# A change to a kernel

A Trainium2 kernel in raw Bass for eight cores. Each change is traced through the code before it is run; then its result is given, and at the end why.

## The inputs

The reference program's inputs, by name, type and shape, before any split over the cores:

~~~text
L0_attn_hidden_states: float32 [4, 512, 512]
L0_attn_Wq: float32 [512, 512]
L0_attn_Wkv: float32 [512, 32]
L0_attn_Wo: float32 [512, 512]
L0_ffn_route_w: float32 [8, 512]
L0_ffn_A: float32 [8, 16, 512]
L0_ffn_Bw: float32 [8, 512, 16]
L1_attn_w_qkv: float32 [1536, 512]
L1_attn_b_qkv: float32 [1536]
L1_attn_w_out: float32 [512, 512]
L1_attn_b_out: float32 [512]
L1_ffn_W_base: float32 [512, 512]
L1_ffn_b_base: float32 [512]
L1_ffn_lora_A: float32 [16, 8, 512]
L1_ffn_lora_B: float32 [16, 512, 8]
L1_ffn_router_W: float32 [16, 512]
L1_ffn_router_b: float32 [16]
L1_ffn_domain_prior: float32 [16]
L1_ffn_active: int32 [4]
~~~

## The kernel

This version passes the check below. Parts that the changes do not touch are left out, as marked.

~~~python
from contextlib import ExitStack
import numpy as np
import concourse.bass as bass
from concourse import mybir
F32 = mybir.dt.float32
F32R = mybir.dt.float32r
BF16 = mybir.dt.bfloat16
I32 = mybir.dt.int32
ALU = mybir.AluOpType
ACT = mybir.ActivationFunctionType
AX = mybir.AxisListType
CORES = 8
P = 128
BATCH, SEQ, D = 4, 512, 512
SHARERS = CORES // BATCH
KC = D // P
QT = SEQ // P
OWN = P // SHARERS
OWN_SEQ = SEQ // SHARERS
OT = OWN_SEQ // P
HEADS, HD = 32, 16
# ... lines 22 to 29 left out
UH = 4
UNITS = HEADS // UH
CH = P // HD
CHUNKS = HEADS // CH
STACKS = 5
PARTS = 3
# ... lines 36 to 38 left out
USED = MAX0 + PARTS
V0 = 64
KV_COLS = V0 + HD
GATED = E0 * R0 + E0
PICKED = Z1 + A1
# ... lines 44 to 55 left out
    at = {g: iter(steps) for g in "AB"}
# ... lines 57 to 63 left out
class Attention:
    def __init__(self, tag, own_k, width, groups, half, pieces, done_with, first, alone, buffers, views=None):
        self.first, self.alone, self.buffers = first, alone, buffers
        self.tag, self.own_k, self.width, self.half = tag, own_k, width, half
        self.queries = width * QT
        self.rows = self.queries // P
# ... lines 70 to 80 left out
        self.at = {item: i for i, item in enumerate(order)}
        self.max_at = {item: i for i, item in enumerate(x for x in order if x[0] == "A")}
    def keys(self, g):
        qt = self.groups[g][0]
        return (qt + 1) * P * (QT // self.rows)
ATT0 = Attention(
    "m_", False, P,
    [(0, (0, 1, 2, 3)), (1, (0, 1)), (1, (2, 3))] + [(qt, (j,)) for qt in (2, 3) for j in range(UH)], 5,
    [(0, (0, 1)), (0, (2, 3)), (1, (1, 2)), (1, (3,)), (2, (2, 3)), (3, (3,))], (2, 4, 5, 6), 4, 3, 3)
ATT1 = Attention(
    "h_", True, OWN,
    [(0, (0, 1)), (0, (2, 3))] + [(1, (j,)) for j in range(UH)], 4,
    [(kt, (0, 1, 2, 3)) for kt in range(QT)],
    (1, 2, 3, 4), 6, 4, 2, (2, 2, 4, 4))
def macaron(nc, w, out):
# ... lines 96 to 108 left out
    with ctx:
        x = sb("x", [P, QT, D])
        act_high, act_low = split("act", [P, KC, SEQ])
        ident, identb = sb("ident", [P, P]), sb("identb", [P, P], BF16)
# ... lines 113 to 120 left out
        w_b1 = sb("w_b1", [Z1 + 1, D])
        gate_b = sb("gate_b", [P, A1])
        b_qk1 = sb("b_qk1", [P, 2 * CHUNKS])
        b_o1 = sb("b_o1", [P, D])
        b_v1 = sb("b_v1", [P, CHUNKS])
        sums = sb("sums", [P, 2, SEQ // HD])
        neg_max = sb("neg_max", [P, QT, UH])
        nm_parts = sb("nm_parts", [P, PARTS * UH * QT], BF16)
        nm_rest = sb("nm_rest", [P, QT, UH])
        nm_rows = sb("nm_rows", [PARTS * UH * QT, P], BF16)
        key_parts = sb("key_parts", [1, 3, SEQ], BF16)
        slope, slope_rest = sb("slope", [HEADS, 2, HD]), sb("slope_rest", [HEADS, 1])
        slope_parts = sb("slope_parts", [HEADS, PARTS], BF16)
        rest = sb("rest", [P, SEQ])
        number8 = sb("number8", [P, E0])
        mx, pick = sb("mx", [P, QT]), sb("pick", [P, QT])
        hit, gate = sb("hit", [P, QT, E0]), sb("gate", [P, QT, E0])
# ... lines 138 to 140 left out
        def shared(first, then):
            made = []
            sizes = [sum((2 if t == BF16 else 4) * int(np.prod(s[1:])) for _, s, t in each) for each in (first, then)]
            with ExitStack() as c:
                made.append([sb(n, s, t, c) for n, s, t in first])
            with ExitStack() as c:
                made.append([sb(n, s, t, c) for n, s, t in then])
            sb(first[0][0] + "_place", [P, max(sizes) // 4])
            return made
        def pair(name, shape):
            return [(name + "_high", shape, F32R), (name + "_low", shape, F32R)]
        full = [P, KC, D]
        (w_ar0, w_b0), (x_own,) = shared([("w_ar0", [P, KC, GATED], F32), ("w_b0", [P, D], F32)],
# ... lines 154 to 160 stand in the diff
        (key_rows, v_first, vv0, k_parts0, slope_rows), (vv1,) = shared(
            [("key_rows", [4, SEQ], F32), ("v_first", [KV_COLS, SEQ], F32), ("vv0", [P, QT, HD, 2], F32),
             ("k_parts0", [HD, TERMS, SEQ], BF16), ("slope_rows", [HEADS, TERMS, SEQ], BF16)],
            [("vv1", [P, QT, HEADS, HD, 2], F32)])
        (q0, kv0, o0), kv1 = shared([("w_q0", full, F32), ("w_kv0", [P, KC, KV_COLS], F32), ("w_o0", full, F32)],
                                    pair("w_v1", full) + pair("w_k1", full))
        w_v1, w_k1 = kv1[0:2], kv1[2:4]
        half_w = [P, KC, D // 2]
        first, then = shared(
            pair("w_q0", full) + pair("w_kv0", [P, KC, KV_COLS])
            + [("Qs0", [USED, STACKS, UH, SEQ], BF16)] + pair("w_o0", full)
            + [("staged", half_w, F32)] + pair("cut", half_w),
            pair("w_base", full) + [("gap", [P, D + P], F32)]
            + [("Qs1", [USED, STACKS, UH, OWN_SEQ], BF16), ("Ks1", [USED, STACKS, UH, SEQ], BF16)] + pair("w_q1", full))
# ... lines 175 to 183 left out
        (lora_a, lora_b), (o_raw,) = shared([("lora_a", [P, D], F32), ("lora_b", [P, D], F32)], [("o_raw", [P, 2, SEQ], F32)])
        (rout,), (wzT,) = shared([("rout", [E1, D], F32)], [("wzT", [Z1 + 1, QT, P], F32)])
# ... lines 186 to 188 left out
        Y = [ps(f"Y{t}", [P, 512]) for t in range(QT)]
        pS = [ps(f"S{i}", [P, 2, 512]) for i in range(2)]
        Z = [pS[t // 2][:, t % 2, :] for t in range(QT)]
        turning, pO = Y[0:3], Y[3]
        slope_dram = dram("slope_terms", (TERMS, HEADS, SEQ), BF16)
        inv_dram = {"m_": dram("inv0", (CHUNKS, CH, SEQ)), "h_": dram("inv1", (CHUNKS, CH, OWN_SEQ))}
        cut_dram = {n: dram(n + "_cut", (2, P, KC, D)) for n in ("w_q1", "w_o1")}
# ... lines 196 to 207 left out
        ln_names = "s_ln xhat xt_ready xt_high "
        F = {"a_": sems("ab_", ln_names + "up_done s_gate wh_done wt_ready wt_done y_ready x_done"),
             "c_": sems("cd_", ln_names + "xt_low z_ready s_gate s_mix lg_done ex_done wz_done wt_ready wt_done y_ready x_done"),
             "p_": sems("pq_", ln_names + "xt_low v_ready v_done")}
        F.update({"b_": F["a_"], "d_": F["c_"], "q_": F["p_"]})
        def nth(tag, t):
            return t + 1 + (QT if tag in ("b_", "d_", "q_") else 0)
# ... lines 215 to 221 stand in the diff
            AT[at.tag] = s
        HEAD0 = [("Q", 0), ("K", 0)] + [("Q", c) for c in range(1, CHUNKS)]
        HEAD1 = [(kind, c) for c in range(CHUNKS) for kind in "KQ"]
        BANKS0 = [Z[0], Z[3], Z[1], Z[2], Y[3]]
        BANKS1 = [Z[0], Z[2], Z[1], Z[3], Y[3], Z[2], Z[3], Y[3]]
        BANK_BEFORE1 = {5: 1, 6: 3, 7: 4}
        START = steps_of("a_", FFN0) + steps_of("p_", ("ln", "T"))
# ... lines 229 to 233 left out
        def tile_of(t):
            return slice(t * P, (t + 1) * P)
        def x_of(tag):
            return x_own if tag == "d_" else x
        def head_items(at):
            return HEAD1 if at.own_k else HEAD0
        def head_bank(at, i):
            return (BANKS1 if at.own_k else BANKS0)[i]
        Q_TERMS, K_TERMS = ((0, 3, 5), (1, 4), (2,)), ((0, 1, 2), (3, 4), (5,))
        def term_slots(at, kind, c):
            if not at.own_k and kind == "K":
                return k_parts0
            parts = q_parts0 if not at.own_k else q_parts1 if kind == "Q" else k_parts1
            return parts[:, TERMS * (c % at.buffers):TERMS * (c % at.buffers + 1)]
        def term(at, kind, c, i):
            return term_slots(at, kind, c)[:, i, 0:at.queries if kind == "Q" else SEQ]
# ... lines 250 to 252 left out
        def scores_view(at, i):
            kt, members = at.pieces[i]
            buf, wide = pS[i % 2], at.queries - kt * at.width
            if not at.own_k:
# ... lines 257 to 261 left out
        def probs_of(at, kt, members):
            if not at.own_k:
                return probs[kt % 2][:, (members[0] - kt) * UH * P:(members[-1] + 1 - kt) * UH * P].rearrange("p (b w) -> p b w", w=UH * P)
            wide = at.queries - kt * at.width
            view = probs[kt % 2][:, 0:UH * wide].rearrange("p (j w) -> p j w", w=wide)
            each = at.views[kt]
            return view if each == len(members) else view.rearrange("p (i j) w -> p i j w", j=each)
        def probs_for(at, kt, j):
            wide = at.queries - kt * at.width
            if at.own_k:
                return probs[kt % 2][:, j * wide:(j + 1) * wide]
            return probs[kt % 2][:, 0:UH * wide].rearrange("p (b j w) -> p b j w", j=UH, w=P)[:, :, j, :]
# ... lines 274 to 279 left out
        def stack_loaded(eng, at, n):
            eng.wait_ge(AT[at.tag]["slopes_in"], 16)
            eng.wait_ge(AT[at.tag]["loaded"][n % STACKS], (UH + n // STACKS * (UH + 1)) * 16)
            if at.own_k:
                eng.wait_ge(AT[at.tag]["keys_loaded"][n % STACKS], (n // STACKS + 1) * UH * 16)
# ... lines 285 to 290 left out
        def load_heads(eng, at, n, kind, stack, out_sem):
            for j in range(UH):
                slots = term_slots(at, kind, n // 2)
                eng.dma_start(stack[0:SLOPE0, n % STACKS, j, :], slots[(n % 2) * UH + j::CH]).then_inc(out_sem, 16)
        def queries(at, n):
            return (Qs1 if at.own_k else Qs0)[:, n % STACKS]
        def keys(at, n, j, rows, cols):
            return Ks1[0:rows, n % STACKS, j, cols] if at.own_k else k_all[0:rows, cols]
        with nc.Block() as block:
            @block.tensor
            def _(pe):
                def products(dst, factors, start=True, stop=True):
                    for i, (a, b) in enumerate(factors):
                        last = pe.matmul(dst, a, b, start=start and i == 0, stop=stop and i == len(factors) - 1)
                    return last
# ... lines 306 to 311 left out
                def act_cols(cols):
                    return lambda k: (act_high[:, k, cols], act_low[:, k, cols])
                def keep_busy(count):
                    for _ in range(count):
                        pe.matmul(Z[3].rearrange("p (k q) -> p k q", q=P), identb[:],
                                  identb[:].unsqueeze(1).broadcast_to([P, 512 // P, P]), start=True, stop=True)
                def turn_rows(tag, t):
                    s = F[tag]
                    keep_busy(BUSY.get((tag, "T", t), 0))
                    pe.wait_ge(s["xhat"], nth(tag, t))
                    for k in range(KC):
                        last = pe.transpose(Y[t][:, k * P:(k + 1) * P], xhat[:, t, k * P:(k + 1) * P], ident[:])
                    last.then_inc(s["xt_ready"], 1)
                def up(tag, t):
# ... lines 326 to 329 left out
                    products(Y[t][:, 0:GATED], [(xT[:, k, tile_of(t)], w_ar0[:, k, :]) for k in range(KC)]
                             ).then_inc(s["up_done"], 1)
                def turn_gated(tag, t):
                    s = F[tag]
                    pe.wait_ge(s["wh_done"], nth(tag, t))
                    pe.transpose(Y[t][:, 0:P], wh[:, t, :], ident[:]).then_inc(s["wt_ready"], 1)
# ... lines 336 to 352 left out
                def turn_mixed(tag, t):
                    s = F[tag]
                    pe.wait_ge(s["wz_done"], nth(tag, t))
                    pe.transpose(Z[t][0:Z1, 0:P], wz[:, t, :], ident[:]).then_inc(s["wt_ready"], 1)
# ... lines 357 to 360 left out
                def values_of_tile(tag, t):
# ... lines 362 to 366 left out
                    products(Y[t][:], thrice(act_cols(tile_of(t)), lambda k: (w_v1[0][:, k, :], w_v1[1][:, k, :]))
                             ).then_inc(s["v_ready"], 1)
                def output(at, t, chunks):
                    s, weights = AT[at.tag], w_o1 if at.own_k else w_o0
                    pe.wait_ge(s["norm_done"], chunks[-1] + 1 + (t if chunks[-1] == CHUNKS - 1 else 0))
                    if chunks[0] == 0:
                        if t == QT - 1:
                            pe.wait_ge(s["o_done"], UNITS)
                        if t == 0:
                            for item in at.items[-TURNS:]:
                                item_read(pe, at, item)
                            if at.own_k:
                                pe.wait_ge(cut_in["w_o1"], 2 * KC * 16)
                            else:
                                pe.wait_ge(high0, 3)
                                pe.wait_ge(low0, 2 + CHUNKS)
                    last = products(Y[t][:], thrice(act_cols(tile_of(t)), lambda k: (weights[0][:, k, :], weights[1][:, k, :]), chunks),
                                    start=chunks[0] == 0, stop=chunks[-1] == CHUNKS - 1)
                    if chunks[-1] == CHUNKS - 1:
                        last.then_inc(s["out_done"], 1)
                run = {"T": turn_rows, "up": up, "down": down, "z": low_rank, "base": base, "experts": experts, "V": values_of_tile}
                def step(tag, name, tiles):
                    for t in tiles:
                        if name == "turn":
                            (turn_gated if tag in ("a_", "b_") else turn_mixed)(tag, t)
                        elif name == "out":
                            output(ATT0 if tag == "m_" else ATT1, t, range(CHUNKS - 1, CHUNKS))
                        elif name in run:
                            run[name](tag, t)
                def project(at, i, kind, c, tokens=slice(0, SEQ)):
                    s = AT[at.tag]
                    cols = slice(c * P, (c + 1) * P)
                    if not at.own_k:
                        weights = w_kv0 if kind == "K" else w_q0
                        cols = slice(0, KV_COLS) if kind == "K" else cols
                    else:
                        weights = w_k1 if kind == "K" else w_q1
                    if at.own_k and kind == "Q":
                        moving = lambda k: tuple(a[:, k, :].rearrange("p (t q) -> p t q", q=P)[:, :, 0:OWN] for a in (act_high, act_low))
                        tokens = slice(0, at.queries)
                    else:
                        moving = lambda k: (act_high[:, k, tokens], act_low[:, k, tokens])
                    if at.own_k and i in BANK_BEFORE1:
                        pe.wait_ge(s["rest_done"], BANK_BEFORE1[i] + 1)
                    last = products(head_bank(at, i)[0:cols.stop - cols.start, tokens],
                                    thrice(lambda k: (weights[0][:, k, cols], weights[1][:, k, cols]), moving))
                    if tokens.stop == (at.queries if kind == "Q" else SEQ):
                        last.then_inc(s["proj"], 1)
                def max_scores(at, n, lo, hi):
                    s = AT[at.tag]
                    for g in range(lo, hi):
# ... lines 418 to 423 left out
                        wide, mask = at.keys(g), causal_own if at.own_k else causal
                        masked = SHARERS * P if at.own_k else P
                        view = turning[at.at[item] % 3][:, 0:len(heads) * wide].rearrange("p (h k) -> p h k", k=wide)
                        for i, j in enumerate(heads):
                            pe.matmul(view[:, i, :], queries(at, n)[0:MAX0, j, tile_of(qt)],
                                      keys(at, n, j, MAX0, slice(0, wide)), start=i == 0, stop=False)
                        pe.matmul(view[:, :, wide - masked:wide], identb[:],
                                  mask[:].unsqueeze(1).broadcast_to([P, len(heads), masked]),
                                  start=False, stop=True).then_inc(s["ready"], 1)
                def max_rows(at, n):
# ... lines 434 to 436 left out
                    rows = PARTS * UH * at.rows
                    pe.matmul(turning[at.at[item] % TURNS][0:rows, 0:P], nm_parts[:, 0:rows], identb[:], start=True, stop=True
                              ).then_inc(s["ready"], 1)
                def scores(at, n, i):
# ... lines 441 to 446 left out
                    if at.own_k:
                        each, wide = at.views[kt], at.queries - kt * at.width
                        for a in range(0, len(members), each):
                            bank = pS[i % 2][:, a // each, 0:each * wide].rearrange("p (j w) -> p j w", w=wide)
                            for b in range(each):
                                j = members[a + b]
                                pe.matmul(bank[:, b, :], keys(at, n, j, USED, tile_of(kt)), queries(at, n)[:, j, kt * at.width:at.queries],
                                          start=b == 0, stop=False)
                            last = pe.matmul(bank[:, :, 0:at.width], identb[:],
                                             causal_t[:, 0:at.width].unsqueeze(1).broadcast_to([P, each, at.width]),
                                             start=False, stop=True)
                    else:
                        for b, qt in enumerate(members):
                            bank = pS[i % 2][:, b, :].rearrange("p (j w) -> p j w", w=P)
                            last = pe.matmul(bank, keys(at, n, 0, USED, tile_of(kt)), queries(at, n)[:, :, tile_of(qt)],
                                             start=True, stop=qt != kt)
                            if qt == kt:
                                last = pe.matmul(bank, identb[:], causal_t[:].unsqueeze(1).broadcast_to([P, UH, P]), start=False, stop=True)
                    last.then_inc(s["s_ready"], 1)
                def values(at, n, kt):
# ... lines 467 to 470 left out
                    if kt == 0 and n == 0:
                        pe.wait_ge(s["rest_done"], len(head_items(at)))
                    for j in range(UH):
                        v = (vv1[:, kt, n * UH + j] if at.own_k else vv0[:, kt]).rearrange("p d s -> p (d s)")
                        last = pe.matmul(pO[32 * j:32 * (j + 1), kt * at.width:at.queries], v, probs_for(at, kt, j),
                                         start=kt == 0, stop=kt == QT - 1)
                    last.then_inc(s["pv_done"], 1)
# ... lines 478 to 487 stand in the diff
                    max_scores(at, 1, 0, at.half)
                    for n in range(UNITS):
                        ahead, after = n + 1 < UNITS, n + 2 < UNITS
                        two = NP - QT
                        scores(at, n, 0)
                        if n == 0:
                            pe.wait_ge(s["rest_done"], len(head_items(at)) - 1)
                            if not at.own_k:
                                pe.wait_ge(s["v_read"], 1)
# ... lines 497 to 524 left out
                            max_scores(at, n + 2, 2, at.half)
                        if not ahead:
                            for t in range(2, at.rows - 1):
                                output(at, t, range(EARLY))
                        values(at, n, 3)
                    pe.wait_ge(s["exp_done"], UNITS * NP)
                    gather(at, UNITS - 2)
                    for t in range(at.rows):
# ... lines 533 to 538 stand in the diff
                        pe.matmul(Y[0][:, k * PICKED:k * PICKED + Z1], lora_a[:, k * P:(k + 1) * P],
                                  sel_er[:].rearrange("p a r -> p (a r)"), start=k == 0, stop=True, skip_group_check=True)
                        last = pe.matmul(Y[0][:, k * PICKED + Z1:(k + 1) * PICKED], rout[:, k * P:(k + 1) * P], sel_e16[:],
                                         start=False, stop=True, skip_group_check=True)
                    last.then_inc(picked, 1)
                    pe.matmul(Y[1][0:Z1, :], sel_er[:].rearrange("p a r -> p (a r)"), lora_b[:], start=True, stop=True).then_inc(picked, 1)
                    pe.matmul(Y[2][:, 0:A1], bias_bc[:], sel_e16[:], start=True, stop=True).then_inc(picked, 1)
                def project_group(tiles):
# ... lines 547 to 564 left out
                pe.wait_ge(low0, 1 + CHUNKS)
# ... lines 566 to 568 left out
                pe.wait_ge(s["v_in"], 1)
                for t in range(QT):
                    last = pe.transpose(Z[3][:, t * HD:(t + 1) * HD],
                                        v_first[V0:KV_COLS, tile_of(t)], ident[V0:KV_COLS, V0:KV_COLS])
                last.then_inc(s["v_ready"], 1)
                pe.wait_ge(s["kv_in"], 16)
# ... lines 575 to 594 left out
                for i, (kind, c) in enumerate(HEAD1):
# ... lines 596 to 603 left out
                    project(ATT1, i, kind, c, slice(first_half.stop, SEQ) if i in EARLY_KEYS else slice(0, SEQ))
# ... lines 605 to 608 left out
            def _(act):
                def take_rows(tag, t):
                    s = F[tag]
                    act.wait_ge(s["xt_ready"], nth(tag, t))
                    act.copy((xT if tag in ("a_", "b_") else act_high)[:, :, tile_of(t)],
                             Y[t][:].rearrange("p (k q) -> p k q", k=KC)).then_inc(s["xt_high"], 1)
                def take_turned(tag, t):
                    s = F[tag]
                    act.wait_ge(s["wt_ready"], nth(tag, t))
                    if tag in ("a_", "b_"):
                        act.copy(whT[:, t, :], Y[t][:, 0:P]).then_inc(s["wt_done"], 1)
                    else:
                        act.copy(wzT[0:Z1, t, :], Z[t][0:Z1, 0:P]).then_inc(s["wt_done"], 1)
                def take_values(tag, t):
                    s = F[tag]
                    act.wait_ge(s["v_ready"], t + 1)
                    act.copy(vv1[:, t, :, :, 0], Y[t][:].rearrange("p (h d) -> p h d", h=HEADS)).then_inc(s["v_done"], 1)
# ... lines 626 to 635 left out
                def high(at, i):
                    s, (kind, c) = AT[at.tag], head_items(at)[i]
                    rows, wide = slice(0, HD if kind == "K" and not at.own_k else P), at.queries if kind == "Q" else SEQ
                    act.wait_ge(s["proj"], i + 1)
                    if c >= at.buffers:
                        for n in (2 * (c - at.buffers), 2 * (c - at.buffers) + 1):
                            if kind == "Q":
                                act.wait_ge(s["loaded"][n], UH * 16)
                            else:
                                act.wait_ge(s["keys_loaded"][n], UH * 16)
                    dst, src = term(at, kind, c, (Q_TERMS if kind == "Q" else K_TERMS)[0][0]), head_bank(at, i)[rows, 0:wide]
                    if at.own_k:
                        col = c + (CHUNKS if kind == "K" else 0)
                        act.activation(dst, src, ACT.Identity, bias=b_qk1[:, col:col + 1]).then_inc(s["hi_done"], 1)
                    else:
                        act.copy(dst, src).then_inc(s["hi_done"], 1)
                def high_again(at, i):
# ... lines 653 to 655 left out
                    act.copy(again(at, kind, c), h.unsqueeze(1).broadcast_to([h.shape[0], 2, h.shape[1]]))
                def middle(at, i):
# ... lines 658 to 660 left out
                    act.copy(m, rest[0:m.shape[0], 0:m.shape[1]]).then_inc(s["mid_done"], 1)
                def middle_again(at, i):
# ... lines 663 to 665 left out
                    act.copy(term(at, kind, c, two), term(at, kind, c, one)).then_inc(s["again_done"], 1)
                def take_picked():
                    act.wait_ge(picked, 1)
                    act.copy(w_z1[0][:].rearrange("p k m -> p (k m)"), Y[0][:, 0:KC * PICKED]).then_inc(pick_read, 1)
                    act.wait_ge(picked, 2)
                    act.copy(w_b1[0:Z1, :], Y[1][0:Z1, :]).then_inc(pick_read, 1)
                    act.wait_ge(picked, 3)
                    act.copy(gate_b[:], Y[2][:, 0:A1]).then_inc(pick_read, 1)
                def copy_max(at, n):
# ... lines 675 to 678 left out
                    rows = PARTS * UH * at.rows
                    act.copy(nm_rows[0:rows, :], turning[at.at[("M", n)] % TURNS][0:rows, 0:P]).then_inc(s["rows_out"], 1)
# ... lines 681 to 687 left out
                def units(at):
                    s, NP = AT[at.tag], len(at.pieces)
                    for n in range(UNITS):
                        for i in range(NP - 2):
                            exps(at, n, i)
                        if n + 1 < UNITS:
                            copy_max(at, n + 1)
                        exps(at, n, NP - 2)
                        exps(at, n, NP - 1)
                        if n >= 2:
# ... lines 698 to 703 stand in the diff
                        for i, (m, (h, _)) in enumerate(((kv0, w_kv0), (q0, w_q0))):
                            act.wait_ge(got_raw0[i], 16)
                            act.copy(h[:], m[:]).then_inc(high0, 1)
                    if tag == "select":
                        act.wait_ge(s_pick, 1)
                        act.activation(lprior[:], prior[:], ACT.Ln).then_inc(prior_log, 1)
                s = AT["m_"]
# ... lines 711 to 717 left out
                act.copy(v_first[V0:KV_COLS, :], head_bank(ATT0, 1)[V0:KV_COLS, :]).then_inc(s["v_in"], 1)
# ... lines 719 to 748 left out
            def _(dve):
                V_SCALE = (1024.0 / 27.0) ** 2
                LN = 9
                def norm(tag, tiles):
                    s, G = F[tag], len(tiles)
                    base = (nth(tag, tiles[0]) - 1) * LN
                    def each(i, op):
                        for j, t in enumerate(tiles):
# ... lines 757 to 759 left out
                    def statistics(t, v, y, a):
                        if tag == "a_":
                            dve.wait_ge(got_x[t], 16)
                        elif tag in ("b_", "d_"):
                            dve.wait_ge(AT["m_" if tag == "b_" else "h_"]["x_done"], t + 1)
                        else:
                            before = {"p_": "a_", "c_": "b_", "q_": "c_"}[tag]
                            dve.wait_ge(F[before]["x_done"], nth(before, t))
# ... lines 768 to 770 left out
                    each(2, lambda t, v, y, a: dve.tensor_scalar(v, mean_var[:, t, 1:2], EPS, V_SCALE, ALU.add, ALU.mult))
                    each(3, lambda t, v, y, a: dve.tensor_scalar(y.bitcast(I32), v.bitcast(I32), -0.5, RSQRT_MAGIC + SIGN_BIT,
                                                                 ALU.mult, ALU.add))
                    each(4, lambda t, v, y, a: dve.scalar_tensor_tensor(a, y, v, y, ALU.mult, ALU.mult))
                    each(5, lambda t, v, y, a: dve.scalar_tensor_tensor(a, a, -10.0 / 3.0, a, ALU.add, ALU.mult))
                    each(6, lambda t, v, y, a: dve.scalar_tensor_tensor(y, a, 5.0, y, ALU.add, ALU.mult))
                    each(7, lambda t, v, y, a: dve.scalar_tensor_tensor(a, y, v, y, ALU.mult, ALU.mult))
                    each(8, lambda t, v, y, a: dve.scalar_tensor_tensor(y, a, -64.0 / 3.0, y, ALU.add, ALU.mult))
                    for j, t in enumerate(tiles):
                        dve.wait_ge(s["s_ln"], base + (LN - 1) * G + j + 1)
                        dve.tensor_scalar(xhat[:, t, :], x_of(tag)[:, t, :], mean_var[:, t, 0:1], ln_y[:, t:t + 1],
                                          ALU.subtract, ALU.mult).then_inc(s["xhat"], 1)
                def low_rows(tag, tiles):
# ... lines 784 to 786 left out
                    for t in tiles:
                        dve.wait_ge(s["xt_high"], nth(tag, t))
                        dve.tensor_tensor(act_low[:, :, tile_of(t)], Y[t][:].rearrange("p (k q) -> p k q", k=KC),
                                          act_high[:, :, tile_of(t)].bitcast(F32), ALU.subtract).then_inc(s["xt_low"], 1)
                def route(tag, tiles):
                    s, G = F[tag], len(tiles)
                    base = 4 * (nth(tag, tiles[0]) - 1)
                    def each(i, op):
                        for j, t in enumerate(tiles):
# ... lines 796 to 801 left out
                    each(1, lambda t, lo, m, p: dve.scalar_tensor_tensor(hit[:, t, :], lo, m, number8[:], ALU.is_ge, ALU.mult))
                    each(2, lambda t, lo, m, p: dve.tensor_reduce(p, hit[:, t, :], AX.X, ALU.min))
                    each(3, lambda t, lo, m, p: dve.tensor_scalar(gate[:, t, :], number8[:], p, m, ALU.is_equal, ALU.mult))
                    each(4, lambda t, lo, m, p: dve.tensor_tensor(wh[:, t, :].rearrange("p (e r) -> p e r", e=E0),
                                                                  Y[t][:, 0:E0 * R0].rearrange("p (e r) -> p e r", e=E0),
                                                                  gate[:, t, :].unsqueeze(2).broadcast_to([P, E0, R0]), ALU.mult))
                def add_half(tag, tiles):
                    s = F[tag]
                    for t in tiles:
                        xt = x_of(tag)[:, t, :]
                        dve.wait_ge(s["y_ready"], nth(tag, t))
                        dve.scalar_tensor_tensor(xt, Y[t][:], 0.5, xt, ALU.mult, ALU.add).then_inc(s["x_done"], 1)
                def logits(tag, tiles):
                    s = F[tag]
                    for t in tiles:
                        dve.wait_ge(s["z_ready"], nth(tag, t))
                        dve.tensor_tensor(lg[:, t, :], Z[t][:, Z1:PICKED], gate_b[:], ALU.add).then_inc(s["s_gate"], 1)
# ... lines 819 to 821 left out
                def mix(tag, tiles):
                    s, G = F[tag], len(tiles)
                    base = 2 * (nth(tag, tiles[0]) - 1)
                    for t in tiles:
                        dve.wait_ge(s["ex_done"], nth(tag, t))
                        dve.reciprocal(rs[:, t:t + 1], sm[:, t:t + 1]).then_inc(s["s_mix"], 1)
                    for j, t in enumerate(tiles):
                        dve.wait_ge(s["s_mix"], base + j + 1)
                        dve.tensor_scalar(al[:, t, :], ex[:, t, :], rs[:, t:t + 1], 2.0, ALU.mult, ALU.mult).then_inc(s["s_mix"], 1)
                    for j, t in enumerate(tiles):
                        dve.wait_ge(s["s_mix"], base + G + j + 1)
                        dve.tensor_tensor(wz[:, t, :].rearrange("p (a r) -> p a r", a=A1),
                                          Z[t][:, 0:Z1].rearrange("p (a r) -> p a r", a=A1),
                                          al[:, t, :].unsqueeze(2).broadcast_to([P, A1, R1]), ALU.mult).then_inc(s["wz_done"], 1)
                def add_output(tag, tiles):
                    s = AT[tag]
                    for t in tiles:
                        xt = (x_own if tag == "h_" else x)[:, t, :]
                        dve.wait_ge(s["out_done"], t + 1)
                        if tag == "h_":
                            dve.wait_ge(s["s_bias"], t + 1)
                        dve.tensor_tensor(xt, Y[t][:], xt, ALU.add).then_inc(s["x_done"], 1)
# ... lines 844 to 846 left out
                def low(at, i):
# ... lines 848 to 850 left out
                    rows, wide = slice(0, h.shape[0]), h.shape[1]
                    src, left = head_bank(at, i)[rows, 0:wide], rest[rows, 0:wide]
# ... lines 853 to 855 left out
                    if at.own_k:
                        col = c + (CHUNKS if kind == "K" else 0)
                        dve.scalar_tensor_tensor(left, src, b_qk1[:, col:col + 1], h, ALU.add, ALU.subtract).then_inc(s["rest_done"], 1)
                    else:
                        dve.tensor_tensor(left, src, h, ALU.subtract).then_inc(s["rest_done"], 1)
                    if i < at.alone:
                        dve.tensor_copy(again(at, kind, c), h.unsqueeze(1).broadcast_to([rows.stop, 2, wide]))
# ... lines 863 to 877 left out
                def split_max(at, n):
                    s = AT[at.tag]
                    parts = nm_parts[:, 0:PARTS * UH * at.rows].rearrange("p (i h t) -> p i t h", i=PARTS, h=UH)
                    found, left = neg_max[:, 0:at.rows, :], nm_rest[:, 0:at.rows, :]
# ... lines 882 to 891 left out
                def normalise_rest(at):
                    for t in range(at.rows // 2, at.rows):
                        normalise_last(at, t)
                def invert_sums(at, c):
                    s = AT[at.tag]
                    for i in range(2):
                        dve.wait_ge(s["packed"][i], (c + 1) * 32)
                    view = sums[:, c % 2, 0:at.queries // HD]
                    dve.reciprocal(view, view).then_inc(s["inverted"], 1)
# ... lines 901 to 907 stand in the diff
                        dve.wait_ge(s["s_norm"], k + 2)
                        dve.scalar_tensor_tensor(l, o, b_v1[:, c:c + 1], h.bitcast(F32), ALU.add, ALU.subtract).then_inc(s["norm_done"], 1)
                    else:
                        dve.tensor_copy(h, o).then_inc(s["s_norm"], 1)
                        dve.wait_ge(s["s_norm"], k + 2)
                        dve.tensor_tensor(l, o, h.bitcast(F32), ALU.subtract).then_inc(s["norm_done"], 1)
# ... lines 914 to 926 stand in the diff
                    split_max(at, 0)
                    if not at.own_k:
                        dve.wait_ge(s["v_ready"], 1)
                        dve.tensor_copy(vv0[:, :, :, 0], Z[3][:, 0:QT * HD].rearrange("p (t d) -> p t d", t=QT)).then_inc(s["v_read"], 1)
                    for i in range(4, len(head_items(at))):
                        low(at, i)
                    maxima(at, 1, 0, at.half)
                    for n in range(UNITS):
# ... lines 935 to 938 left out
                            invert_sums(at, n // 2 - 1)
                        if at.own_k and 2 <= n < 2 + OT:
                            if n == 2:
                                dve.wait_ge(own_in, QT * 16)
                            xt = x_own[:, n - 2, :]
                            dve.tensor_tensor(xt, xt, b_o1[:], ALU.add).then_inc(s["s_bias"], 1)
                        if n + 2 < UNITS:
# ... lines 946 to 951 stand in the diff
                    ins.then_inc(s_pick, 1)
                    dve.wait_ge(s_pick, k)
                def picks_first():
                    dve.wait_ge(got_raw1, 7 * 16)
                    dve.wait_ge(iotas, 3)
                    one(1, dve.tensor_scalar(prior[:], prior[:], 1e-12, None, ALU.add))
                    one(2, dve.tensor_copy(act_f[:], act_i[:]))
                    one(3, dve.tensor_scalar(act_n[:], act_f[:], 0.0, float(E1), ALU.is_lt, ALU.mult))
# ... lines 960 to 963 left out
                def picks_rest():
# ... lines 965 to 969 left out
                    one(12, dve.tensor_tensor(sel_er[:], sel_e[:].unsqueeze(2).broadcast_to([P, A1, R1]),
                                              sel_r[:].unsqueeze(1).broadcast_to([P, A1, R1]), ALU.mult))
# ... lines 972 to 974 left out
                    one(15, dve.tensor_scalar(bias_bc[:], ones16[:], rb[:, 0:1], None, ALU.mult))
                    one(16, dve.memset(wzT[Z1:Z1 + 1, :, :], 1.0))
                def query_weights_low(c):
                    cols = slice(c * P, (c + 1) * P)
                    dve.wait_ge(high0, 2)
                    dve.tensor_tensor(w_q0[1][:, :, cols], q0[:, :, cols], w_q0[0][:, :, cols].bitcast(F32), ALU.subtract).then_inc(low0, 1)
# ... lines 981 to 1001 left out
                dve.tensor_scalar(causal[:], pos_row[:, 0:P], pos_col[:, 0:1], MASKED, ALU.is_gt, ALU.mult).then_inc(masks, 1)
                dve.tensor_scalar(causal_t[:], pos_row[:, 0:P], pos_col[:, 0:1], MASKED, ALU.is_lt, ALU.mult).then_inc(masks, 1)
                dve.tensor_scalar(causal_own[:], pos_row[:], pos_col[:, 1:2], MASKED, ALU.is_gt, ALU.mult).then_inc(masks, 1)
# ... lines 1005 to 1021 left out
            def _(pool):
                places = {"w_v1": w_v1, "w_k1": w_k1, "w_base": w_base}
                def half_cols(i):
                    return slice(HALVES[i][1] * (D // 2), (HALVES[i][1] + 1) * (D // 2))
                def load_half(i):
                    pool.dma_start(staged[:], w[HALVES[i][0]].rearrange("(c p) m -> p c m", p=P)[:, :, half_cols(i)]).then_inc(got_staged, 16)
                def split_half(i):
                    name, cols = HALVES[i][0], half_cols(i)
                    cuts = sum(n not in places for n, _ in HALVES[:i])
                    if name in places:
                        h, l = (p[:, :, cols] for p in places[name])
# ... lines 1033 to 1039 left out
                    for k in range(KC):
                        last = pool.tensor_copy(h[:, k], staged[:, k])
                    last.then_inc(split1, 1)
                    pool.wait_ge(split1, 2 * i + 1)
                    for k in range(KC):
                        last = pool.tensor_tensor(l[:, k], staged[:, k], h[:, k].bitcast(F32), ALU.subtract)
                    last.then_inc(split1, 1)
# ... lines 1047 to 1049 left out
                    if name not in places:
                        for p in range(2):
                            pool.dma_start(cut_dram[name][p, :, :, cols], cut[p][:].bitcast(F32)).then_inc(cut_stored, 16)
                pool.memset(ident[:], 0.0).then_inc(zeroed, 1)
# ... lines 1054 to 1058 left out
                for m in (ident, identb):
# ... lines 1060 to 1079 left out
                pool.tensor_copy(slope_rows[:].rearrange("h (k i) t -> h k i t", i=PARTS),
                                 slope_parts[:].unsqueeze(1).unsqueeze(3).broadcast_to([HEADS, TERMS // PARTS, PARTS, SEQ])
# ... lines 1082 to 1085 left out
                for k in range(KC):
                    last = pool.tensor_copy(w_o0[0][:, k], o0[:, k])
                last.then_inc(high0, 1)
                pool.wait_ge(high0, 3)
                for k in range(KC):
                    for half in (slice(0, D // 2), slice(D // 2, D)):
                        last = pool.tensor_tensor(w_o0[1][:, k, half], o0[:, k, half], w_o0[0][:, k, half].bitcast(F32), ALU.subtract)
                last.then_inc(low0, 1)
                pool.wait_ge(low0, 2 + CHUNKS)
                for i in range(len(HALVES)):
                    split_half(i)
                pool.wait_ge(AT["m_"]["out_done"], QT)
                for t in range(QT):
                    pool.memset(vv1[:, t, :, :, 1], 1.0).then_inc(ones_in, 1)
                for n in range(UNITS):
                    terms_done(pool, ATT1, HEAD1.index(("K", n // 2)))
                    if n == 0:
                        pool.wait_ge(AT["m_"]["out_done"], QT)
# ... lines 1104 to 1106 left out
            def _(sp):
                def chunks(name):
                    return w[name].rearrange("(c p) m -> p c m", p=P)
                def load_stack(at, n):
                    s, stack = AT[at.tag], Qs1 if at.own_k else Qs0
# ... lines 1112 to 1114 left out
                    if n >= STACKS:
                        sp.dma_start(stack[SLOPE0:MAX0, n % STACKS], slope_dram[:, n * UH:(n + 1) * UH, 0:at.queries]
                                     ).then_inc(s["loaded"][n % STACKS], 16)
                def load_slopes(at):
                    stack = (Qs1 if at.own_k else Qs0)[SLOPE0:MAX0]
                    sp.dma_start(stack.rearrange("k n j t -> k (n j) t"), slope_dram[:, 0:STACKS * UH, 0:at.queries]
                                 ).then_inc(AT[at.tag]["slopes_in"], 16)
                def load_max(at, n):
                    s, rows = AT[at.tag], PARTS * UH * at.rows
                    sp.wait_ge(s["rows_out"], n + 1)
                    sp.dma_start(queries(at, n)[MAX0:USED, :, :], nm_rows[0:rows, :]).then_inc(s["max_in"], 16)
                def pack(at, n):
                    s, c, r = AT[at.tag], n // 2, (n % 2) * UH * HD
                    rows = slice(r, r + UH * HD)
                    if n % 2 == 0 and c >= 2:
                        sp.wait_ge(s["norm_done"], c - 1)
                        sp.wait_ge(s["inv_out"], (c - 1) * 16)
                    sp.wait_ge(s["o_done"], n + 1)
                    sp.dma_start(sums[rows, c % 2, 0:at.queries // HD], o_raw[1:P:2 * HD, n % 2, 0:at.queries]
                                 ).then_inc(s["packed"][n % 2], 16)
                    sp.dma_start(oT[rows, c % 2, 0:at.queries], o_raw[0:P:2, n % 2, 0:at.queries]).then_inc(s["packed"][n % 2], 16)
                def store_inverses(at, c):
                    s = AT[at.tag]
                    sp.wait_ge(s["inverted"], c + 1)
                    sp.dma_start(inv_dram[at.tag][c].rearrange("h (d q) -> (h d) q", d=HD), sums[:, c % 2, 0:at.queries // HD]
                                 ).then_inc(s["inv_out"], 16)
                def load_inverses(at, c):
                    s = AT[at.tag]
# ... lines 1143 to 1149 stand in the diff
                    for n in range(UNITS):
                        if n + 1 < UNITS:
                            load_max(at, n + 1)
                        if n % 2 == 0 and n >= 2:
                            store_inverses(at, n // 2 - 1)
                            load_inverses(at, n // 2 - 1)
                        if at.own_k and 1 <= n <= KC:
# ... lines 1157 to 1161 left out
                        if n // 2 < CHUNKS - 1:
# ... lines 1163 to 1173 left out
                for k in range(2):
                    sp.dma_start(slope[:, k, :], w["slopes"][:, k, :, 0:HD]).then_inc(got_slope, 16)
# ... lines 1176 to 1189 left out
                for k in range(3):
                    sp.dma_start(k_all[SLOPE0 + k * PARTS:SLOPE0 + (k + 1) * PARTS, :],
                                 key_parts[:, k:k + 1, :].broadcast_to([1, PARTS, SEQ])).then_inc(keys_in, 16)
# ... lines 1193 to 1199 left out
                sp.dma_start(k_all[0:SLOPE0, :], k_parts0[:]).then_inc(s["kv_in"], 16)
# ... lines 1201 to 1203 left out
                sp.wait_ge(s["out_done"], QT)
# ... lines 1205 to 1208 left out
                sp.dma_start(Ks1[SLOPE0:USED].rearrange("k n j t -> k (n j) t"),
                             k_all[SLOPE0:USED, :].unsqueeze(1).broadcast_to([USED - SLOPE0, STACKS * UH, SEQ])).then_inc(keys1_in, 16)
                load_slopes(ATT1)
                for t in range(QT):
                    sp.wait_ge(F["c_"]["x_done"], t + 1)
# ... lines 1214 to 1217 left out
                for t in range(OT):
                    sp.wait_ge(F["d_"]["x_done"], nth("d_", t))
                    sp.dma_start(out[t], x_own[:, t, :]).then_inc(stored, 16)
                sp.wait_ge(stored, OT * 16)
HALVES = [("w_q1", 0), ("w_v1", 0), ("w_q1", 1), ("w_v1", 1), ("w_o1", 0), ("w_k1", 0), ("w_o1", 1), ("w_k1", 1),
# ... lines 1223 to 1225 left out
def kernel(**inputs):
# ... lines 1227 to 1229 left out
    def by_dim(m):
        return m.reshape(*m.shape[:-1], CHUNKS, CH, HD).swapaxes(-1, -2).reshape(m.shape)
# ... lines 1232 to 1234 left out
    slopes = (HD ** 0.5 * 2.0 ** (-0.25 * np.arange(1, HEADS + 1))).astype(np.float32)
    hi = (slopes.view(np.uint32) & np.uint32(0xFFFFF000)).view(np.float32)
    same = {
        "ar0": np.concatenate([g["L0_ffn_A"].reshape(E0 * R0, D).T, g["L0_ffn_route_w"].T], axis=1),
        "b0": g["L0_ffn_Bw"].transpose(0, 2, 1).reshape(E0 * R0, D),
        "wq0": by_dim(g["L0_attn_Wq"]),
        "wkv0": np.concatenate([kv[:, :HD]] * 3 + [np.zeros_like(kv[:, :HD]), kv[:, HD:]], axis=1),
        "wo0": g["L0_attn_Wo"],
        "w_q1": by_dim(wqkv[:, :D]),
        "w_k1": by_dim(wqkv[:, D:2 * D]),
        "w_v1": wqkv[:, 2 * D:],
        "w_o1": g["L1_attn_w_out"].T,
        "bqk1": np.concatenate([by_dim(b_qkv[:D]), by_dim(b_qkv[D:2 * D])]).reshape(2 * CHUNKS, P).T,
        "bv1": b_qkv[2 * D:].reshape(CHUNKS, P).T,
# ... lines 1249 to 1251 left out
        "lora_a": g["L1_ffn_lora_A"].reshape(E1 * R1, D),
        "lora_b": g["L1_ffn_lora_B"].transpose(0, 2, 1).reshape(E1 * R1, D),
# ... lines 1254 to 1280 left out
    rows = np.stack([r.results[c]["out_x"] for c in range(CORES)]).reshape(BATCH, SHARERS, QT, OWN, D)
    return np.ascontiguousarray(rows.transpose(0, 2, 1, 3, 4).reshape(BATCH, SEQ, D))
~~~

## The check

Each version is built for the chip and then run in the instruction-level simulator with its race detector on. The run must end, and the outputs must be finite and agree with the reference within bounds. A version can fail by a data race, a semaphore race, a deadlock, NaN or inf, wrong values, a read of memory that it has not written, or a refusal by the build. The simulator fills memory that was never written with NaN and refuses most reads of bytes that still belong to an earlier tile.

## Change 1, to the kernel above

~~~diff
--- before.py
+++ after.py
@@ -154,7 +154,7 @@
                                          [("x_own", [P, OT, D], F32)])
         (q_parts0,), (q_parts1, k_parts1) = shared([("q_parts0", [P, 3 * TERMS, SEQ], BF16)],
                                                    [("q_parts1", [P, 2 * TERMS, OWN_SEQ], BF16), ("k_parts1", [P, 2 * TERMS, SEQ], BF16)])
-        (xhat,), (oT, den) = shared([("xhat", [P, QT, D], F32)], [("oT", [P, 2, SEQ], F32), ("den", [P, 2, SEQ], F32)])
+        (xhat,), (oT, den, last_inv) = shared([("xhat", [P, QT, D], F32)], [("oT", [P, 2, SEQ], F32), ("den", [P, SEQ], F32), ("last_inv", [P, QT, P], F32)])
         (xT, wh, whT), probs = shared([("xT", [P, KC, SEQ], F32), ("wh", [P, QT, E0 * R0], F32), ("whT", [P, QT, P], F32)],
                                       [("probs0", [P, UH * SEQ], F32), ("probs1", [P, UH * (SEQ - P)], F32)])
         k_all = sb("k_all", [USED, SEQ], BF16)
@@ -215,7 +215,7 @@
         AT = {}
         for at in (ATT0, ATT1):
             s = sems(at.tag, "proj hi_done rest_done mid_done lo_done again_done ready bank_read s_split max_split rows_out max_in slopes_in s_ready exp_done pv_done o_done "
-                             "gathered inverted inv_out inv_in norm_done s_norm out_done x_done " + ("s_bias" if at.own_k else "kv_in v_in v_ready v_read"))
+                             "gathered turned_sums last_inverted last_wide spread inverted inv_out inv_in norm_done s_norm out_done x_done " + ("s_bias" if at.own_k else "kv_in v_in v_ready v_read"))
             s["keys_loaded"] = [sem(f"{at.tag}keys_loaded{i}") for i in range(STACKS if at.own_k else 0)]
             s["loaded"] = [sem(f"{at.tag}loaded{i}") for i in range(STACKS)]
             s["packed"] = [sem(f"{at.tag}packed{i}") for i in range(2)]
@@ -478,10 +478,17 @@
                 def gather(at, n):
                     s, r = AT[at.tag], (n % 2) * UH * HD
                     pe.wait_ge(s["o_done"], n + 1)
-                    for i, bank in enumerate(Z[0:2]):
-                        last = pe.matmul(bank[r:r + UH * HD, 0:at.queries], ident[:, i:P:2], o_raw[:, n % 2, 0:at.queries],
-                                         start=True, stop=True)
-                    last.then_inc(s["gathered"], 1)
+                    for t in range(at.rows):
+                        last = pe.matmul(Z[1][:, t * CH + (n % 2) * UH:t * CH + (n % 2 + 1) * UH], o_raw[:, n % 2, tile_of(t)],
+                                         ident[:, 1:P:2 * HD], start=True, stop=True)
+                    last.then_inc(s["turned_sums"], 1)
+                    pe.matmul(Z[0][r:r + UH * HD, 0:at.queries], ident[:, 0:P:2], o_raw[:, n % 2, 0:at.queries],
+                              start=True, stop=True).then_inc(s["gathered"], 1)
+                def spread_inverses(at):
+                    s = AT[at.tag]
+                    for t in range(at.rows):
+                        pe.wait_ge(s["last_wide"], t + 1)
+                        pe.transpose(Z[2][:, tile_of(t)], last_inv[:, t, :], ident[:]).then_inc(s["spread"], 1)
                 def units(at):
                     G, NP, s = len(at.groups), len(at.pieces), AT[at.tag]
                     mid = (at.half + G + 1) // 2
@@ -533,6 +540,8 @@
                         output(at, t, range(EARLY if t < max(2, at.rows - 1) else 0, CHUNKS - 1))
                         if t == 0:
                             gather(at, UNITS - 1)
+                        if t == 1:
+                            spread_inverses(at)
                 def pick_active():
                     pe.wait_ge(s_pick, PICKS)
                     for k in range(KC):
@@ -698,6 +707,10 @@
                             act.wait_ge(s["packed"][n % 2], (n // 2) * 32)
                         act.wait_ge(s["pv_done"], (n + 1) * QT)
                         act.copy(o_raw[:, n % 2, 0:at.queries], pO[:, 0:at.queries]).then_inc(s["o_done"], 1)
+                    act.wait_ge(s["last_inverted"], 1)
+                    for t in range(at.rows):
+                        act.copy(last_inv[:, t, :].rearrange("p (h d) -> p h d", h=CH),
+                                 hit[:, t, :].unsqueeze(2).broadcast_to([P, CH, HD])).then_inc(s["last_wide"], 1)
                 for (tag, name), tiles in merged(START, GROUPS, START_ORDER):
                     step(tag, name, tiles)
                     if tag == "cut":
@@ -901,7 +914,7 @@
                 def normalise(at, c, src, cols, inverses, k):
                     s, o = AT[at.tag], oT[:, c % 2, cols]
                     h, l = act_high[:, c, cols], act_low[:, c, cols]
-                    dve.tensor_tensor(o, src, den[:, inverses, cols], ALU.mult).then_inc(s["s_norm"], 1)
+                    dve.tensor_tensor(o, src, inverses, ALU.mult).then_inc(s["s_norm"], 1)
                     dve.wait_ge(s["s_norm"], k + 1)
                     if at.own_k:
                         dve.tensor_scalar(h, o, b_v1[:, c:c + 1], None, ALU.add).then_inc(s["s_norm"], 1)
@@ -914,13 +927,19 @@
                 def normalise_chunk(at, c):
                     dve.wait_ge(AT[at.tag]["inv_in"], (c + 1) * 16)
                     cols = slice(0, at.queries)
-                    normalise(at, c, oT[:, c % 2, cols], cols, 0, 2 * c)
+                    normalise(at, c, oT[:, c % 2, cols], cols, den[:, cols], 2 * c)
                 def normalise_last(at, t):
-                    s, c, k, cols = AT[at.tag], CHUNKS - 1, 2 * (CHUNKS - 1) + 3 * t, tile_of(t)
+                    s, c, cols = AT[at.tag], CHUNKS - 1, tile_of(t)
+                    dve.wait_ge(s["spread"], t + 1)
+                    normalise(at, c, oT[:, c % 2, cols], cols, Z[2][:, cols], 2 * (c + t) + 1)
+                def invert_last(at):
+                    s = AT[at.tag]
+                    dve.wait_ge(s["turned_sums"], 2)
+                    dve.reciprocal(hit[:, 0:at.rows, :], Z[1][:, 0:at.rows * CH].rearrange("p (t h) -> p t h", h=CH)
+                                   ).then_inc(s["last_inverted"], 1)
                     dve.wait_ge(s["gathered"], 2)
-                    dve.reciprocal(den[:, 1, cols], Z[1][:, cols]).then_inc(s["s_norm"], 1)
-                    dve.wait_ge(s["s_norm"], k + 1)
-                    normalise(at, c, Z[0][:, cols], cols, 1, k + 1)
+                    dve.tensor_copy(oT[:, (CHUNKS - 1) % 2, 0:at.queries], Z[0][:, 0:at.queries]).then_inc(s["s_norm"], 1)
+                    dve.wait_ge(s["s_norm"], 2 * (CHUNKS - 1) + 1)
                 def units(at):
                     G, s = len(at.groups), AT[at.tag]
                     maxima(at, 0, 0, G)
@@ -946,6 +965,7 @@
                             maxima(at, n + 2, 0, at.half)
                         if n % 2 == 1 and n >= 3:
                             normalise_chunk(at, (n - 3) // 2)
+                    invert_last(at)
                     for t in range(at.rows // 2):
                         normalise_last(at, t)
                 def one(k, ins):
@@ -1143,7 +1163,7 @@
                     sp.wait_ge(s["inv_out"], (c + 1) * 16)
                     if c:
                         sp.wait_ge(s["norm_done"], c)
-                    sp.dma_start(den[:, 0, 0:at.queries], inv_dram[at.tag][c].unsqueeze(1).broadcast_to([CH, HD, at.queries])
+                    sp.dma_start(den[:, 0:at.queries], inv_dram[at.tag][c].unsqueeze(1).broadcast_to([CH, HD, at.queries])
                                  ).then_inc(s["inv_in"], 16)
                 def units(at):
                     load_max(at, 0)
~~~

### Trace

1. Hunks in order.
- `den` shrinks to [P, SEQ]; `last_inv` [P, QT, P] F32 joins the `xhat` place.
- Four semaphore names per attention are added: `turned_sums`, `last_inverted`, `last_wide`, `spread`.
- PE `gather` puts turned sums in Z[1] and outputs in Z[0]; new `spread_inverses` transposes `last_inv` into Z[2].
- The PE loop calls `spread_inverses` at t == 1.
- ACT, after its units, widens `hit` into `last_inv`.
- DVE `normalise` takes the inverses as an operand, `normalise_chunk` uses `den[:, cols]`, `normalise_last` reads Z[2], and new `invert_last` writes `hit` and `oT` slot 1.
- SP loads `den` without the slot index.

2. Space. Is the `xhat` place large enough? `xhat` is 4·512·4 = 8192 bytes. `oT` 4096 + `den` 2048 + `last_inv` 4·128·4 = 2048 gives 8192, so there is no growth.

3. Shapes. `hit` is [P, QT, E0], and the copy broadcasts it to [P, CH, HD] with CH = 128/16 = 8. E0's definition is left out, but the tile named `number8` is [P, E0] and a 128-wide `wh` transposes into `whT`; E0 = 8 fits both. `ident[:, 1:P:2 * HD]` selects columns 1, 33, 65, 97, four of them, matching the UH = 4 output columns. Those are the sum rows that `pack` takes with `o_raw[1:P:2 * HD]`. The result is out[q, j] = o_raw[32j+1, q]. For n = 6 the columns are t·8+0..3, for n = 7 t·8+4..7, so 32 columns in all for ATT0 (rows = 4) and 16 for ATT1 (OWN = 64, queries = 256, rows = 2).

4. Do repeated `start=True` matmuls in Z[1] destroy earlier columns? The Trainium skill's PSUM page states that the first-matmul flag clears bits, not data, and none of these groups accumulates. The earlier columns survive. Z[0] takes rows 0:64 and then 64:128, as before.

5. Layout of the inverses. `last_inv[q, t, h*16+d]` transposes to row h·16+d, column q. Z[0] rows are r + 16j + d through `ident[:, 0:P:2]`. The two agree, and the product is the same quotient as before.

6. Counting `s_norm`. Chunks 0, 1, 2 give 2 each: 6. `invert_last` increments to 7 and waits 2·3+1 = 7. `normalise_last(0)` has k = 7: it increments to 8, waits 8, increments to 9, waits 9. With t = 1, k = 9; with t = 3, k = 13, ending at 15. The in-place `oT` reads are each covered. `norm_done` reaches 3 and then 4+t, which `output` expects.

7. Can the new loop deadlock? PE runs `output(at, 0, ...)`, needing norm_done 3. DVE gives that at n = 7 through `normalise_chunk(2)`, ahead of `invert_last`. PE then runs `gather(7)`, turned_sums = 2 and gathered = 2. DVE inverts, last_inverted = 1; ACT, whose last o_raw copy is already issued, widens tiles 0..rows−1. PE does `output(at, 1, ...)` and spreads. ATT1 has rows = 2, so t == 1 exists there too. The chain ends without a cycle.

8. Is `oT` slot 1 still in use when `tensor_copy` overwrites it? The SP lines printed show a guard `if n // 2 < CHUNKS - 1:`; its body is left out. The old `normalise_last` also wrote that slot as `o`. Chunk 1's reads were DVE's own at n = 5. Nothing printed opposes the copy.

9. `hit` and `last_inv` lifetimes. `hit` is rewritten by a later `route`, which follows x_done, out_done, norm_done, spread and last_wide. `xhat` of the next block follows the same chain, and PE has read every `last_inv` tile by the last `spread`. ACT's first write to `last_inv` comes long after PE turned the `p_` rows. These are ordered.

10. `den` with one slot: the load waits `norm_done` c before chunk c, so chunk c−1 has finished reading. The former slot 1 is no longer used.

11. Operand rules. `tensor_tensor(o, src, inverses)` has `src` = `oT` in SBUF and Z[2] in PSUM, a single PSUM input. The reciprocal reads Z[1] alone and writes SBUF. PE writes PSUM only, with F32 operands. All are legal.

12. Banks at the tail. Z[0] and Z[1] are read only after both gathers. Z[2] is different. PE executes, per t, `pe.wait_ge(s["last_wide"], t + 1)` and `pe.transpose(Z[2][:, tile_of(t)], ...).then_inc(s["spread"], 1)`. DVE waits `spread >= t + 1` and reads `Z[2][:, cols]`. All tiles lie in one 2 KiB bank: tile 0 in bytes 0..511, tile 1 in 512..1023, tile 3 ending at 2047.

13. What orders the transpose of tile 1 against DVE's read of tile 0? PE's second trip waits only for `last_wide` 2, and ACT increments that with no wait on DVE: its loop issues all copies after the single `last_inverted` wait. DVE's read of tile 0 starts at `spread` 1, provided its `tensor_copy` from Z[0] is done. No `s_norm` or `norm_done` wait sits between PE's transposes. The PE write to tile 1 and the DVE read of tile 0 are therefore concurrent in one bank, across all four quadrants. The skill's PSUM page says a TensorE write and a VectorE read on the same bank and quadrant collide even at disjoint columns. In ATT0 tiles 2 and 3 repeat this; in ATT1 it occurs once.

14. Could timing hide it? ACT's copies and DVE's short ops are of similar length, and DVE may be held a little by the Z[0] copy of 512 columns. On some schedules all four transposes finish first; nothing guarantees it. Printed code elsewhere raises one increment after the last write of a bank, as with `v_ready` after four transposes into Z[3].

15. Weighing. Arithmetic, counts, space and liveness close. The unordered pair in Z[2] stays open: same bank, disjoint bytes. The forecast is a PSUM bank conflict, met first in ATT0's tail, with some chance that it goes unreported because the bytes differ or the timing separates them.

Verdict before the run: it fails with a data race (chance of passing: 40 in 100).

### Result

The version failed with a data race.

~~~text
PsumBankConflict: PSUM bank conflict (core 0): DVE READ(S1) and the earlier PE WRITE(S1) both use PSUM bank 6, partitions 0-31, and nothing orders them: the earlier instruction is PE instruction #680 and engine DVE is only synchronized with PE instructions through #677.
Prior Instruction I-1014 :  PE Matmult wait:S[m_last_wide]>=4 out=[dt.float32@S1_set+384:[[1024, 128], [1, 128]]] in=[dt.float32@ident_set:[[128, 128], [1, 128]], dt.float32@last_inv_set+384:[[512, 128], [1, 128]]] start_tensor_calc=True stop_tensor_calc=True is_transpose=True tile_size=(128, 128) tile_position=(0, 0)  update:S[m_spread]++1
Current Instruction I-3334 : DVE TensorTensor wait:S[m_spread]>=1 out=[dt.float32@oT_set+512:[[1024, 128], [1, 128]]] in=[dt.float32@oT_set+512:[[1024, 128], [1, 128]], dt.float32@S1_set:[[1024, 128], [1, 128]]] op=AluOpType.mult  update:S[m_s_norm]++1
~~~

## Trying a fix

Step 13 found it: DVE I-3334 waits only `m_spread` >= 1, which covers PE through #677, while I-1014, PE #680, writes tile 3 of the same bank 6. DVE must wait for all `at.rows` transposes before its first read of `Z[2]`.

~~~diff
--- before.py
+++ after.py
@@ -931,5 +931,5 @@
                 def normalise_last(at, t):
                     s, c, cols = AT[at.tag], CHUNKS - 1, tile_of(t)
-                    dve.wait_ge(s["spread"], t + 1)
+                    dve.wait_ge(s["spread"], at.rows)
                     normalise(at, c, oT[:, c % 2, cols], cols, Z[2][:, cols], 2 * (c + t) + 1)
                 def invert_last(at):
~~~

`spread` reaches 4 in ATT0 and 2 in ATT1, so every PE write to `Z[2]` precedes the first DVE read. After `output(at, 1, ...)`, the transposes need only `last_wide`, which follows `last_inverted`; no `norm_done` of the last chunk is needed, so no cycle arises. Counts and space stay unchanged. The risk left is a hidden fault in left-out step order, above all around `normalise_rest` and the reused `xhat` place. Chance of passing: 88 in 100.

The patched version passed the check.

The pass confirms that with all `at.rows` transposes ahead of DVE's first read of `Z[2]` the conflict is gone and no deadlock or wrong value follows; the patched version was not run on a chip. The patch cures the fault. It gives up the overlap of the first multiplies with the later transposes, which one bank never allowed safely. Another cure was possible, so the try's "must" is too strong: later tiles could go to another free bank. The transposed sums and the inverses spread through `Z[2]` stay, and the check reported no other fault.

## Why change 1 failed

The rule is that of the skill's PSUM page: a TensorE write and a VectorE read must not meet in one bank and 32-partition quadrant, and disjoint columns do not help. A wait on the first of several increments leaves the later writes to that bank open.

Before the change `normalise_last` read Z[0] and Z[1] only after `gathered` 2, behind the last gather's writes to both.

A chip can be harmed: by that page, overlapping accesses raise `PSUM_COLLISION` and can return wrong data. Whether they overlap in time here is not run.

The trace in hindsight. The forecast was right. Step 13 decided it. It names tiles 1 and 0; the message names the pair of tiles 3 and 0, and step 13 comes nearest to it with "tiles 2 and 3 repeat this".

Step 12 is false in "read only after both gathers": the Z[1] read waits only for `turned_sums` 2, which PE raises before the second gather's Z[0] matmul. That is harmless, since the banks differ.

Step 15's doubt that it "goes unreported because the bytes differ" is settled: it was reported. Step 3 took E0 = 8 by inference, and step 8 rested partly on a left-out guard body. The pass of the patched version opposes neither.

To carry over. When a producer fills one PSUM bank tile by tile with an increment per tile, check that each reader's access is ordered against every PE write to the same bank and quadrant: the reader waits for the last write, or the later writes wait for the read, or the later tiles go to another bank. Disjoint columns are no protection.
